# Layer norm, state-space scan, top-two expert feed-forward, product and residual

A Trainium2 kernel in raw Bass, and a series of changes to it. Each change is traced through the code, then its result is given.

The kernel loads `x` in 16 chunks of four 128-token tiles; the vector engine computes moments per chunk and releases them by chunk group, the scalar engine takes the root, and the vector engine refines it into `rstd` and `shift`. The vector, Pool and scalar engines each scale some tiles of a chunk, the sync engine stores the normalized rows, and the tensor engine transposes them for the router and for the state-space input. The vector engine picks two experts per token and builds one-hot matrices, which the tensor engine multiplies into a table from expert slots to tokens. Expert steps gather rows through that table, run a gated feed-forward with high and low weight parts, and scatter-add the weighted results, while the vector engine runs the state scan. Every cross-engine order comes from explicit counting semaphores such as `meanvar_ready`, `root_ready`, `rstd_ready`, `onehot_ready` and `xn_stored`.

## The inputs

The reference program's inputs, by name, type and shape:

~~~text
L0_attn_x: float32 [8, 1024, 256]
L0_attn_log_A: float32 [256]
L0_attn_B_w: float32 [256, 256]
L0_attn_B_b: float32 [256]
L0_attn_C_w: float32 [256, 256]
L0_attn_C_b: float32 [256]
L0_ffn_Wr: float32 [256, 8]
L0_ffn_br: float32 [8]
L0_ffn_W1: float32 [8, 256, 512]
L0_ffn_W3: float32 [8, 256, 512]
L0_ffn_W2: float32 [8, 512, 256]
~~~

## The kernel

This version passes the check below. Parts that the changes do not touch are left out, as marked.

~~~python
from contextlib import ExitStack, contextmanager
import concourse.bass as bass
from concourse import mybir
P = 128
BATCH, SEQ, D = 8, 1024, 256
E, I = 8, 512
N_STATE = 256
EPS = 1e-5
T = BATCH * SEQ
TILES = T // P
CT = 4
CHUNKS = TILES // CT
CW = CT * P
KD = D // P
ROW = D + 2
KI = I // P
KN = N_STATE // P
TW = 2 * P
EXP_TILES = 2 * T // TW + E - 1
SLOT_TILES = EXP_TILES * TW // P
SLOTS = SLOT_TILES * P
PAIRS = 2 * TILES
W_COLS = 2 * KD * I + KI * D
W3_AT, W2_AT = KD * I, 2 * KD * I
W_PARTS = ((0, KD * I), (W3_AT, KD * I), (W2_AT, KI * D))
LO_AT = W2_AT
LN_GROUPS = ((0, 2), (2, 4), (4, 8), (8, 12), (12, 14), (14, 16))
LN_GROUP = [n for n, (a, b) in enumerate(LN_GROUPS) for c in range(a, b)]
XN_HOME = CHUNKS - 2
DVE_TILES, POOL_TILES, ACT_TILES = (0,), (1,), (2, 3)
Q = 32
LOWEST = -3.0e38
XG_RING, Y_RING, OH_RING = 4, 2, 3
CB_ROWS = (0, 32)
S_BANKS = ((0, 1), (2, 3), (4, 6), (5, 7))
ZERO_PARTS = 4
BX_BEFORE, BX_AFTER = 7, 12
BATCH_TILES = 4
BATCHES = TILES // BATCH_TILES
@contextmanager
def loop(eng, start, end, step):
    with eng.Fori(0, (end - start) // step) as n:
        yield n * step + start
def build(nc, x, log_A, B_w, B_b, C_w, C_b, Wr, br, W1, W3, W2, out):
    f32, f32r, bf16, i32 = mybir.dt.float32, mybir.dt.float32r, mybir.dt.bfloat16, mybir.dt.int32
    ALU, ACT, AX = mybir.AluOpType, mybir.ActivationFunctionType, mybir.AxisListType
    x_v = x.rearrange("b (j p) d -> p (b j) d", p=P)
    out_v = out.rearrange("b (j p) d -> p (b j) d", p=P)
    xn_rows = nc.dram_tensor("xn_rows", [T + TW, ROW], f32).ap()
    xn_v = xn_rows[0:T, 0:D].rearrange("(j p) d -> p j d", p=P)
    weights_v = xn_rows[0:T, D:ROW].rearrange("(j p) k -> p j k", p=P)
    y_rows = nc.dram_tensor("y_rows", [T + TW, D], f32).ap()
    y_v = y_rows[0:T, :].rearrange("(j p) d -> p j d", p=P)
    ctx = ExitStack()
    with ctx:
        def sb(name, shape, dt, where=ctx):
            return where.enter_context(nc.sbuf_tensor(name, shape, dt))
        def sem(name):
            return ctx.enter_context(nc.semaphore(name))
# ... lines 60 to 103 left out
        def xn_of(c):
            part = h_sb[:, c * CT * D:(c + 1) * CT * D] if c < XN_HOME else scratch[:, (c - XN_HOME) * CT * D:(c - XN_HOME + 1) * CT * D]
            return part.rearrange("p (t d) -> p t d", t=CT)
# ... lines 107 to 109 left out
        def late(cols, dt=f32):
            at = cursor[0]
            cursor[0] += cols
            assert cursor[0] <= BATCH * KN * SEQ
            v = h_sb[:, at:at + cols]
            return v if dt == f32 else v.bitcast(dt)
# ... lines 116 to 131 left out
        logitsT = late(2 * CW)
        def one_hot_places(flat, tiles, cols):
            return flat[:, 0:tiles * 2 * cols].rearrange("p (n c k) -> p n c k", n=tiles, k=2)
        edge_L = one_hot_places(logitsT[:, 0:CW].bitcast(bf16), 2, P)
# ... lines 136 to 145 left out
        slot_i, part_i = t0_i[:, 0:PAIRS], t1_i[:, 0:PAIRS]
        pool_u, pool_t, pool_v = (tab[0][:, n * SLOT_TILES:n * SLOT_TILES + EXP_TILES] for n in range(3))
        bank = [ctx.enter_context(nc.psum_tensor(f"bank{n}", [P, 512], f32)) for n in range(8)]
        ps_logitsT, ps_logits = bank[6], (bank[4], bank[5], bank[7], bank[6])
# ... lines 150 to 158 left out
        A_ready = sem("A_ready")
        BwT_psum, BwT_ready = sem("BwT_psum"), sem("BwT_ready")
        stats_ready, meanvar_ready, root_ready, rstd_ready = sem("stats_ready"), sem("meanvar_ready"), sem("root_ready"), sem("rstd_ready")
        xn_dve_ready, xn_pool_ready, xn_act_ready = sem("xn_dve_ready"), sem("xn_pool_ready"), sem("xn_act_ready")
        xnT_psum, xnT_ready, router_done = sem("xnT_psum"), sem("xnT_ready"), sem("router_done")
        Wr_ready, logitsT_ready, logits_psum = sem("Wr_ready"), sem("logitsT_ready"), sem("logits_psum")
        dve_step, waits_passed = sem("dve_step"), sem("waits_passed")
        top2_ready, rank_psum, slots_ready = sem("top2_ready"), sem("rank_psum"), sem("slots_ready")
        ratio_ready, weights_ready, w_stored = sem("ratio_ready"), sem("weights_ready"), sem("w_stored")
        zeros_ready, rows_zeroed, token_step_ready = sem("zeros_ready"), sem("rows_zeroed"), sem("token_step_ready")
        edges_psum, edges_ready = sem("edges_psum"), sem("edges_ready")
        hist_psum, hist_ready, cum_psum, cum_ready = sem("hist_psum"), sem("hist_ready"), sem("cum_psum"), sem("cum_ready")
        onehot_ready, onehot_used, table_psum, tables_ready = sem("onehot_ready"), sem("onehot_used"), sem("table_psum"), sem("tables_ready")
        tiles_ready = sem("tiles_ready")
        bx_psum, bx_ready = sem("bx_psum"), sem("bx_ready")
        raw_loaded = [sem(f"raw_loaded{n}") for n in (1, 3, 2)]
        w_high = [sem(f"w_high{n}") for n in (1, 3, 2)]
        w_low = [sem(f"w_low{n}") for n in (1, 3, 2)]
        xg_loaded = [sem(f"xg_loaded{q}") for q in range(XG_RING)]
        xT_psum, xh_ready, xl_ready = sem("xT_psum"), sem("xh_ready"), sem("xl_ready")
        gate_psum, up_psum, silu_ready, h_ready = sem("gate_psum"), sem("up_psum"), sem("silu_ready"), sem("h_ready")
        hh_ready, hl_ready = sem("hh_ready"), sem("hl_ready")
        tile_done, y_low_ready, y_ready = sem("tile_done"), sem("y_low_ready"), sem("y_ready")
        slot_weighed, choice_ready = sem("slot_weighed"), sem("choice_ready")
        y_stored = [sem(f"y_stored{q}") for q in range(Y_RING)]
# ... lines 184 to 190 left out
        def h_half(g0, q):
            return h_sb[:, bass.ds(g0 * SEQ, KN * SEQ)].rearrange("p (m s) -> p m s", m=KN)[:, :, q * CW:(q + 1) * CW]
        def wait_apart(eng, semaphore, value):
            eng.wait_ge(semaphore, value)
            eng.sem_inc(waits_passed, 1)
        def w_part(n, low):
            at, cols = W_PARTS[n]
            if n == 2:
                return W_sb[:, 2 * at:2 * (at + cols)].rearrange("p (k s d) -> p k s d", k=KI, s=2)[:, :, low, :]
            return W_sb[:, low * LO_AT + at:low * LO_AT + at + cols]
        def raw_part(n):
            at, cols = W_PARTS[n]
            return raw[:, at:at + cols].rearrange("p (k d) -> p k d", k=KI) if n == 2 else raw[:, at:at + cols]
        block = ctx.enter_context(nc.Block())
        @block.sync
        def _(eng):
            def wait_xn(c):
                eng.wait_ge(xn_dve_ready, c + 1)
                eng.wait_ge(xn_pool_ready, c + 1)
                eng.wait_ge(xn_act_ready, c + 1)
            for c in range(CHUNKS):
                eng.dma_start(x_sb[:, c * CT:(c + 1) * CT, :], x_v[:, c * CT:(c + 1) * CT, :]).then_inc(x_loaded[c], 16)
            for c in range(CHUNKS):
                wait_xn(c)
                eng.dma_start(xn_v[:, c * CT:(c + 1) * CT, :], xn_of(c)).then_inc(xn_stored[c // 2], 16)
            W_v = (W1.rearrange("e (k p) i -> p e k i", p=P), W3.rearrange("e (k p) i -> p e k i", p=P),
                   W2.rearrange("e (k p) d -> p e k d", p=P))
            def zero_rows():
                eng.wait_ge(zeros_ready, 1)
                for n in range(ZERO_PARTS):
                    j = TILES // ZERO_PARTS
                    eng.dma_start(y_v[:, n * j:(n + 1) * j, :], zeros[:, 0:D].unsqueeze(1).broadcast_to([P, j, D])).then_inc(rows_zeroed, 16)
                for rows in (xn_rows, y_rows):
                    cols = rows.shape[1]
                    eng.dma_start(rows[T:T + TW, :].rearrange("(t p) d -> p t d", p=P),
                                  zeros[:, 0:cols].unsqueeze(1).broadcast_to([P, 2, cols])).then_inc(rows_zeroed, 16)
            eng.wait_ge(bx_psum, 2 * 2)
            for e in range(E):
                for n, (at, cols) in enumerate(W_PARTS):
                    if e:
                        eng.wait_ge(w_low[n], e)
# ... lines 232 to 234 left out
                    k = W_v[n].shape[2]
                    eng.dma_start(raw[:, at:at + cols].rearrange("p (k i) -> p k i", k=k), W_v[n][:, e, :, :]).then_inc(raw_loaded[n], 16)
            for n in range(3):
                eng.wait_ge(w_low[n], E)
# ... lines 239 to 242 left out
            for q in range(Y_RING):
                eng.wait_ge(y_stored[q], 32 * len(range(q, EXP_TILES, Y_RING)))
            for c in range(CHUNKS):
                eng.dma_start(yy[:, c, :].rearrange("p (t d) -> p t d", t=CT), y_v[:, c * CT:(c + 1) * CT, :]).then_inc(y_loaded[c], 16)
# ... lines 247 to 249 left out
            for n in range(2):
                at = (CHUNKS - 1) * CT + n * CT // 2
                eng.wait_ge(out_ready, 2 * CHUNKS - 1 + n)
                eng.dma_start(out_v[:, at:at + CT // 2, :], x_sb[:, at:at + CT // 2, :]).then_inc(out_stored, 16)
            eng.wait_ge(out_stored, 16 * (CHUNKS + 1))
        @block.gpsimd
        def _(eng):
            done = [0]
            def link(ins):
                done[0] += 1
                ins.then_inc(pool_step, 1)
                eng.wait_ge(pool_step, done[0])
            for m in (ident, before, edge_step):
                eng.memset(m[:, :], 0.0 if m is ident else 1.0).then_inc(pool_step, 1)
            eng.memset(ones, 1.0)
            eng.memset(eps_sb[:, :], EPS)
            eng.memset(zero_bf[:, :], 0.0)
            eng.memset(Wr_q[:, :, :], 0.0)
            eng.iota(iota_two, [[1, SLOT_TILES], [0, 2]], base=0, channel_multiplier=0, allow_small_or_imprecise_dtypes=True)
            eng.iota(iota_f, [[1, SLOT_TILES]], base=0, channel_multiplier=0, allow_small_or_imprecise_dtypes=True)
            eng.iota(token_val, [[0, 1]], base=1, channel_multiplier=1, allow_small_or_imprecise_dtypes=True)
            eng.iota(rank_desc, [[-1, E]], base=E, channel_multiplier=0, allow_small_or_imprecise_dtypes=True)
            done[0] += 3
            eng.wait_ge(pool_step, done[0])
            eng.affine_select(out=ident[:, :], in_=ident[:, :], compare_op=ALU.not_equal, fill=1.0, base=0,
                              pattern=[[-1, P]], channel_multiplier=1)
            eng.affine_select(out=edge_step, in_=edge_step, compare_op=ALU.is_gt, fill=1.0 - TILES, base=P - E,
                              pattern=[[0, 1]], channel_multiplier=-1)
            eng.affine_select(out=before, in_=before, compare_op=ALU.is_gt, fill=0.0, base=0,
                              pattern=[[1, P]], channel_multiplier=-1).then_inc(consts_ready, 1)
            for c in range(CHUNKS):
                wait_apart(eng, rstd_ready, LN_GROUP[c] + 1)
                for t in POOL_TILES:
                    last = eng.tensor_scalar(xn_of(c)[:, t, :], x_sb[:, c * CT + t, :], meanvar[:, c, t, 0:1], rstd[:, c, t:t + 1],
                                             ALU.subtract, ALU.mult)
                last.then_inc(xn_pool_ready, 1)
            eng.wait_ge(bx_psum, 2 * 3)
            eng.memset(zeros, 0.0).then_inc(zeros_ready, 1)
            eng.wait_ge(slots_ready, 1)
            eng.wait_ge(edges_psum, 1)
            tile_no = iota_f[:, 0:EXP_TILES]
            link(eng.tensor_scalar(pool_t, tile_no, starts[:, 1:2], None, ALU.is_equal))
            for e in range(2, E):
                link(eng.tensor_scalar(pool_u, tile_no, starts[:, e:e + 1], float(e), ALU.is_equal, ALU.mult))
                link(eng.tensor_tensor(pool_t, pool_t, pool_u, ALU.add))
            eng.tensor_copy(new_expert[:, :], pool_t).then_inc(tiles_ready, 1)
            eng.wait_ge(cum_psum, 1)
            link(eng.iota(trash, [[0, EXP_TILES], [P, 2]], base=T, channel_multiplier=1, allow_small_or_imprecise_dtypes=True))
            wait_apart(eng, cum_ready, 1)
            link(eng.tensor_scalar(token_step, cum, float(P), -1.0, ALU.mult, ALU.add))
            eng.tensor_tensor(token_step, token_step, trash, ALU.subtract).then_inc(token_step_ready, 1)
            def gather(i):
                for t in range(2):
                    eng.indirect_dma_start(out=xg[:, i % XG_RING, t, :], out_offset=None, in_=xn_rows,
                                           in_offset=bass.IndirectOffsetOnAxis(ap=token_idx[:, 2 * i + t:2 * i + t + 1], axis=0))\
                       .then_inc(xg_loaded[i % XG_RING], 16)
            def scatter(i):
                wait_apart(eng, y_ready, i + 1)
                if i:
                    eng.wait_ge(y_stored[(i - 1) % Y_RING], 32 * ((i - 1) // Y_RING + 1))
                for t in range(2):
                    eng.indirect_dma_start(out=y_rows,
                                           out_offset=bass.IndirectOffsetOnAxis(ap=token_idx[:, 2 * i + t:2 * i + t + 1], axis=0),
                                           in_=y_sb[:, i % Y_RING, t, :], in_offset=None, bounds_check=T + TW - 1, oob_is_err=True,
                                           compute_op=ALU.add)\
                       .then_inc(y_stored[i % Y_RING], 16)
# ... lines 316 to 318 left out
            eng.wait_ge(rows_zeroed, 16 * (ZERO_PARTS + 2))
            eng.wait_ge(bx_psum, 2 * BX_AFTER)
            eng.wait_ge(w_stored, 16)
            for i in range(XG_RING):
# ... lines 323 to 329 left out
        def _(eng):
# ... lines 331 to 334 left out
            eng.dma_start(br_sb[:, :], br.rearrange("(a e) -> a e", a=1).broadcast_to([P, E])).then_inc(small_loaded, 16)
            def keep_xnT(c):
                eng.wait_ge(xnT_psum, c + 1)
                for k in range(KD):
                    last = eng.activation(xnT[:, c, k, :], bank[c % 2 * 2 + k][:, :], ACT.Copy)
                last.then_inc(xnT_ready, 1)
            def keep_logits(g):
                eng.wait_ge(router_done, g + 1)
                if g >= 2:
                    eng.wait_ge(logits_psum, g - 1)
                eng.activation(logitsT[:, g % 2 * CW:(g % 2 + 1) * CW], ps_logitsT[:, :], ACT.Copy).then_inc(logitsT_ready, 1)
            def take_root(n):
                a, b = LN_GROUPS[n]
                eng.wait_ge(meanvar_ready, n + 1)
                eng.activation(root[:, a * CT:b * CT].rearrange("p (c t) -> p c t", t=CT), meanvar[:, a:b, :, 1], ACT.Sqrt,
                               bias=eps_sb[:, :]).then_inc(root_ready, 1)
            def scale_xn(c):
                eng.wait_ge(rstd_ready, LN_GROUP[c] + 1)
                for t in ACT_TILES:
                    last = eng.activation(xn_of(c)[:, t, :], x_sb[:, c * CT + t, :], ACT.Identity,
                                          scale=rstd[:, c, t:t + 1], bias=shift[:, c, t:t + 1])
                last.then_inc(xn_act_ready, 1)
            eng.wait_ge(consts_ready, 1)
            take_root(0)
            eng.wait_ge(BwT_psum, 1)
            eng.activation(BwT[:, :, :], bank[5][:, :].rearrange("p (k n) -> p k n", k=KD), ACT.Copy).then_inc(BwT_ready, 1)
            eng.wait_ge(small_loaded, 64)
            eng.activation(Wr_q[:, :, 0:E], Wr_sb[:, :, :], ACT.Copy).then_inc(Wr_ready, 1)
            for c in range(CHUNKS):
                scale_xn(c)
                if c:
                    keep_xnT(c - 1)
                if c + 1 < CHUNKS and LN_GROUP[c + 1] > LN_GROUP[c]:
                    take_root(LN_GROUP[c + 1])
                if c >= 7 and c % 4 == 3:
                    keep_logits(c // 4 - 1)
            keep_xnT(CHUNKS - 1)
            keep_logits(CHUNKS // 4 - 1)
            def keep_bx(c0, q, m):
                eng.wait_ge(bx_psum, 2 * (c0 + q) + m + 1)
                if q == m == 0 and c0 < XN_HOME:
                    eng.wait_ge(xn_stored[c0 // 2], 32)
                eng.activation(h_half(c0, q)[:, m, :], bank[2 * q + m][:, :], ACT.Identity,
                               bias=Bb_sb[:, m:m + 1]).then_inc(bx_ready, 1)
            for c in range(BX_BEFORE):
                if c == 2:
                    eng.wait_ge(top2_ready, 1)
                    eng.activation(weights[:, :, 1], m2, ACT.Exp).then_inc(ratio_ready, 1)
                if c == 3:
                    eng.activation(A_sb[:, :], A_sb[:, :], ACT.Sigmoid).then_inc(A_ready, 1)
                    eng.wait_ge(weights_ready, 1)
                    eng.dma_start(weights_v, weights[:, :, :], allow_slow_non_contiguous=True).then_inc(w_stored, 16)
                for m in range(KN):
                    keep_bx(c // 2 * 2, c % 2, m)
            for c in range(BX_BEFORE, BX_AFTER):
                for m in range(KN):
                    keep_bx(c // 2 * 2, c % 2, m)
            def high(n):
                eng.activation(w_part(n, 0), raw_part(n), ACT.Copy).then_inc(w_high[n], 1)
            def next_expert(i):
                return eng.value_load(new_expert[0:1, bass.ds(i, 1)], min_val=0, max_val=E - 1)
            def high_if(e, n):
                with eng.If(e > 0):
                    eng.wait_ge(raw_loaded[n], e * 16 + 16)
                    high(n)
            eng.wait_ge(table_psum, 1)
            for n in range(3):
                eng.wait_ge(raw_loaded[n], 16)
                high(n)
            for c in range(BX_AFTER, CHUNKS):
                if c == CHUNKS - 2:
                    eng.wait_ge(tables_ready, 1)
                    eng.wait_ge(tiles_ready, 1)
                for m in range(KN):
                    keep_bx(c // 2 * 2, c % 2, m)
            def x_high(i):
                eng.wait_ge(xT_psum, i + 1)
                eng.activation(xh[:, :], ps_xT[:, :], ACT.Copy).then_inc(xh_ready, 1)
            def silu(i, n):
                if not isinstance(i, int) or i:
                    eng.wait_ge(hl_ready, 2 * i + (n - 1))
                eng.wait_ge(gate_psum, 2 * i + (n + 1))
                eng.activation(hbuf[:, n * 512:(n + 1) * 512], ps_gate[n][:, :], ACT.Silu).then_inc(silu_ready, 1)
            def h_high(i, r, n):
                eng.wait_ge(h_ready, 2 * i + (n + 1))
                eng.activation(hh[:, r, n * 512:(n + 1) * 512], hbuf[:, n * 512:(n + 1) * 512], ACT.Copy).then_inc(hh_ready, 1)
            def keep_y_low(i):
                eng.wait_ge(slot_weighed, i + 1)
                for t in range(2):
                    eng.activation(y_low[:, t, :], ps_y[t][:, D:2 * D], ACT.Identity, scale=w_slot[:, bass.ds(2 * i + t, 1)]).then_inc(y_low_ready, 1)
            def keep_C():
                eng.wait_ge(c_loaded, 48)
                eng.activation(Cb_hi[CB_ROWS[1]:CB_ROWS[1] + 1, :], Cb_raw[CB_ROWS[1]:CB_ROWS[1] + 1, :], ACT.Copy).then_inc(Cb_hi_ready, 1)
                eng.wait_ge(rows_cleared, 1)
                for n in range(2):
                    eng.activation(Cb_rows[0:1, n * D:(n + 1) * D], Cb_raw[0:1, :], ACT.Copy).then_inc(Cb_ready, 1)
                eng.wait_ge(CwT_psum, 1)
                eng.activation(CwT[:, :], bank[6][:, :], ACT.Copy).then_inc(CwT_ready, 1)
            def expert_step(i, r, y=True, gate=True, xT=True):
                if y:
# ... lines 435 to 470 left out
        def _(eng):
            done = [0]
            def link(ins, between=lambda: None):
                done[0] += 1
                ins.then_inc(dve_step, 1)
                between()
                eng.wait_ge(dve_step, done[0])
            def moments(c, between):
                eng.wait_ge(x_loaded[c], 16)
                for t in range(CT):
                    last = eng.bn_stats(stats[:, c % 4, t, :], x_sb[:, c * CT + t, :])
                last.then_inc(stats_ready, 1)
                between()
                wait_apart(eng, stats_ready, c + 1)
                for t in range(CT):
                    last = eng.bn_aggr(meanvar[:, c, t, :], stats[:, c % 4, t, :])
                return last
            def invert_root(n, a, b, between):
                mean, var = meanvar[:, a:b, :, 0], meanvar[:, a:b, :, 1]
                r0, t0, t1 = (v[:, at + a * CT:at + b * CT].rearrange("p (c t) -> p c t", t=CT)
                              for v, at in ((root, 0), (newton, 0), (newton, TILES)))
                r = rstd[:, a:b, :]
                eng.wait_ge(root_ready, n + 1)
                link(eng.reciprocal(r0, r0), between)
                link(eng.scalar_tensor_tensor(out=t0, in0=var, scalar=EPS, in1=r0, op0=ALU.add, op1=ALU.mult), between)
                link(eng.scalar_tensor_tensor(out=t1, in0=t0, scalar=-0.5, in1=r0, op0=ALU.mult, op1=ALU.mult), between)
                link(eng.scalar_tensor_tensor(out=r, in0=t1, scalar=1.5, in1=r0, op0=ALU.add, op1=ALU.mult), between)
                eng.scalar_tensor_tensor(out=shift[:, a:b, :], in0=mean, scalar=-1.0, in1=r, op0=ALU.mult, op1=ALU.mult).then_inc(rstd_ready, 1)
            scaled, can_scale = [0], [0]
            def scale_one():
                if scaled[0] < can_scale[0]:
                    c = scaled[0]
                    for t in DVE_TILES:
                        last = eng.tensor_scalar(xn_of(c)[:, t, :], x_sb[:, c * CT + t, :], meanvar[:, c, t, 0:1], rstd[:, c, t:t + 1],
                                                 ALU.subtract, ALU.mult)
                    last.then_inc(xn_dve_ready, 1)
                    scaled[0] += 1
            for n, (a, b) in enumerate(LN_GROUPS):
                for c in range(a, b):
                    last = moments(c, scale_one)
                last.then_inc(meanvar_ready, 1)
                scale_one()
                invert_root(n, a, b, scale_one)
                wait_apart(eng, rstd_ready, n + 1)
                can_scale[0] = b
            while scaled[0] < CHUNKS:
                scale_one()
            def tiles(v):
                return v.rearrange("p (j e) -> p j e", e=E)
            def per_tile(v):
                return v.unsqueeze(2).broadcast_to([P, TILES, E])
            def per_expert(v):
                return v.unsqueeze(1).broadcast_to([P, TILES, E])
            T0, T1, T2, T3 = (tiles(v) for v in tab)
            eng.wait_ge(xn_stored[BATCH - 1], 32)
            eng.wait_ge(xnT_psum, CHUNKS)
            br_tiles = br_sb[:, :].unsqueeze(1).broadcast_to([P, CT * 4, E]).rearrange("p (c t) e -> p c t e", c=4)
# ... lines 528 to 533 left out
            for top, choice, left in ((m1, T1, T0), (m2, T2, T2)):
                if top is m2:
                    link(eng.scalar_tensor_tensor(out=T2, in0=T1, scalar=LOWEST, in1=T0, op0=ALU.mult, op1=ALU.add))
                link(eng.tensor_reduce(top, left, AX.X, ALU.max))
                link(eng.tensor_tensor(choice, left, per_tile(top), ALU.is_equal))
                link(eng.tensor_tensor(choice, choice, per_expert(rank_desc), ALU.mult))
                link(eng.tensor_reduce(key, choice, AX.X, ALU.max))
                link(eng.tensor_tensor(choice, per_tile(key), per_expert(rank_desc), ALU.is_equal))
# ... lines 542 to 563 left out
            link(eng.tensor_tensor(T0, T0, per_expert(base), ALU.add))
            eng.tensor_tensor(T1, T1, T3, ALU.mult).then_inc(slots_ready, 1)
            link(eng.tensor_tensor(T2, T2, T3, ALU.mult))
            by_choice = slot.rearrange("p (j k) -> p j k", k=2)
            eng.tensor_reduce(by_choice[:, :, 0], T1, AX.X, ALU.add)
            link(eng.tensor_reduce(by_choice[:, :, 1], T2, AX.X, ALU.add))
            def halves(value, value_i, part, lo, hi):
                link(eng.tensor_copy(value_i, value))
                link(eng.tensor_single_scalar(part, value_i, P - 1, ALU.bitwise_and))
                link(eng.tensor_copy(lo, part))
                link(eng.tensor_single_scalar(part, value_i, 7, ALU.logical_shift_right))
                link(eng.tensor_copy(hi, part))
            halves(slot, slot_i, part_i, slot_lo, slot_hi)
            eng.wait_ge(edges_psum, 1)
            link(eng.tensor_copy(edge, ps_edges[:, :].rearrange("p (g c) -> p g c", g=4)[:, :, 0]))
            halves(edge, edge_i, edge_part, edge_lo, edge_hi)
            def one_hots(out, index, tiles, cols):
                iota = iota_two[:, 0:2 * cols].rearrange("p (c k) -> p c k", k=2).unsqueeze(1).broadcast_to([P, tiles, cols, 2])
                two = index.rearrange("p (n k) -> p n k", k=2).unsqueeze(2).broadcast_to([P, tiles, cols, 2])
                return eng.tensor_tensor(out, iota, two, ALU.is_equal)
            def batch(b):
                r, at = b % OH_RING, slice(b * 2 * BATCH_TILES, (b + 1) * 2 * BATCH_TILES)
                if b >= OH_RING:
                    eng.wait_ge(onehot_used, b - OH_RING + 1)
                def compare_hi():
                    one_hots(R_ring[r], slot_hi[:, at], BATCH_TILES, SLOT_TILES)
                link(one_hots(L_ring[r], slot_lo[:, at], BATCH_TILES, P), compare_hi)
                flat = L_ring[r].rearrange("p n c k -> p (n c k)")
                eng.tensor_scalar(flat, flat, token_val, None, ALU.mult).then_inc(onehot_ready, 1)
            def edge_tiles():
                one_hots(edge_R, edge_hi, 2, SLOT_TILES)
            link(one_hots(edge_L, edge_lo, 2, P), edge_tiles)
            last_edges = edge_L[:, 1, :, 1]
            eng.tensor_scalar(last_edges, last_edges, edge_step, None, ALU.mult).then_inc(edges_ready, 1)
            eng.wait_ge(hist_psum, 1)
            eng.tensor_copy(hist, ps_hist[:, 0:SLOT_TILES]).then_inc(hist_ready, 1)
            batch(0)
            eng.wait_ge(cum_psum, 1)
            link(eng.tensor_tensor_scan(t0, ones[:, 0:1].broadcast_to([P, SLOT_TILES]), ps_cum[:, SLOT_TILES:2 * SLOT_TILES], 0.0, ALU.mult, ALU.add))
            link(eng.tensor_tensor(t0, t0, ps_cum[:, SLOT_TILES:2 * SLOT_TILES], ALU.subtract))
            eng.tensor_tensor(cum, t0, ps_cum[:, 0:SLOT_TILES], ALU.add).then_inc(cum_ready, 1)
            for b in range(1, BATCHES):
                batch(b)
            eng.wait_ge(token_step_ready, 1)
            eng.wait_ge(table_psum, 1)
            first, second = ps_val[:, 0:SLOT_TILES], ps_val[:, SLOT_TILES:2 * SLOT_TILES]
            link(eng.tensor_copy(val, first))
            link(eng.tensor_tensor(val, val, second, ALU.add))
            link(eng.scalar_tensor_tensor(out=t0, in0=val, scalar=1.0, in1=token_step, op0=ALU.is_ge, op1=ALU.mult))
            link(eng.tensor_tensor(val, val, trash, ALU.add))
            eng.tensor_tensor(token_idx[:, :], t0, val, ALU.add).then_inc(tables_ready, 1)
            eng.tensor_scalar(choice_of[:, :], second, 1.0, None, ALU.is_ge).then_inc(choice_ready, 1)
            def low(n):
                eng.tensor_tensor(w_part(n, 1), raw_part(n), w_part(n, 0).bitcast(f32), ALU.subtract).then_inc(w_low[n], 1)
            def next_expert(i):
                return eng.value_load(new_expert[0:1, bass.ds(i, 1)], min_val=0, max_val=E - 1)
            def low_if(e, n):
                with eng.If(e > 0):
                    eng.wait_ge(w_high[n], e + 1)
                    low(n)
            def x_low(i, q):
                eng.wait_ge(xh_ready, i + 1)
                eng.tensor_tensor(xl[:, :], ps_xT[:, :], xh[:, :].bitcast(f32), ALU.subtract).then_inc(xl_ready, 1)
                for t in range(2):
                    at = bass.ds(2 * i + t, 1)
                    last = eng.scalar_tensor_tensor(out=w_slot[:, at], in0=xg[:, q, t, D + 1:D + 2], scalar=choice_of[:, at],
                                                    in1=xg[:, q, t, D:D + 1], op0=ALU.mult, op1=ALU.add)
                last.then_inc(slot_weighed, 1)
            def mul_up(i, n):
                eng.wait_ge(silu_ready, 2 * i + (n + 1))
                eng.wait_ge(up_psum, 2 * i + (n + 1))
                half = hbuf[:, n * 512:(n + 1) * 512]
                eng.tensor_tensor(half, half, ps_up[n][:, :], ALU.mult).then_inc(h_ready, 1)
            def h_low(i, r, n):
                cols = slice(n * 512, (n + 1) * 512)
                eng.wait_ge(hh_ready, 2 * i + (n + 1))
                eng.tensor_tensor(hl[:, r, cols], hbuf[:, cols], hh[:, r, cols].bitcast(f32), ALU.subtract).then_inc(hl_ready, 1)
            def add_y(i, r, stored):
                for t in range(2):
                    eng.wait_ge(y_low_ready, 2 * i + (t + 1))
                    if stored is not None and t == 0:
                        eng.wait_ge(y_stored[r], stored)
                    last = eng.scalar_tensor_tensor(out=y_sb[:, r, t, :], in0=ps_y[t][:, 0:D], scalar=w_slot[:, bass.ds(2 * i + t, 1)],
                                                    in1=y_low[:, t, :], op0=ALU.mult, op1=ALU.add)
                last.then_inc(y_ready, 1)
            def expert_step(i, n, stored=None, w2=True, gate=True, xT=True):
                r = n % 2
                if w2:
# ... lines 652 to 677 left out
            def step_and_scan(i0, n, **how):
                expert_step(i0 + n, n, **how)
                h_b = h_sb[:, bass.ds(i0 * (KN * SEQ // 4), KN * SEQ)]
                at = n * CW
                if n % 2:
                    eng.wait_ge(scan_done, i0 + n)
                eng.tensor_tensor_scan(h_b[:, at:at + CW], A_sb[:, n // 2:n // 2 + 1].broadcast_to([P, CW]),
                                       h_b[:, at:at + CW], h_b[:, at - 1:at] if n % 2 else 0.0,
                                       ALU.mult, ALU.add).then_inc(scan_done, 1)
            for n in range(4):
                step_and_scan(0, n, w2=n > 0, stored=32 if n == 3 else None)
# ... lines 689 to 710 left out
            def apply(c):
                eng.wait_ge(g_ready, c + 1)
                for n, b in enumerate(S_BANKS[c % len(S_BANKS)]):
                    two = yy[:, c, n * 512:(n + 1) * 512]
                    eng.wait_ge(s_psum, 2 * c + n + 1)
                    eng.tensor_tensor(two, two, bank[b][:, :], ALU.mult).then_inc(u_ready, 1)
            def add_x(c, n):
                eng.wait_ge(u_ready, 2 * c + n + 1)
                x_g = x_sb[:, c * CT + n * CT // 2:c * CT + (n + 1) * CT // 2, :].rearrange("p t d -> p (t d)")
                eng.tensor_tensor(x_g, yy[:, c, n * 512:(n + 1) * 512], x_g, ALU.add).then_inc(out_ready, 1)
# ... lines 721 to 728 left out
        def _(eng):
# ... lines 730 to 735 left out
            def transpose_xn(c):
                eng.wait_ge(xn_dve_ready, c + 1)
                eng.wait_ge(xn_pool_ready, c + 1)
                eng.wait_ge(xn_act_ready, c + 1)
                if c >= 2:
                    eng.wait_ge(xnT_ready, c - 1)
                for k in range(KD):
                    for t in range(CT):
                        last = eng.transpose(bank[c % 2 * 2 + k][:, t * P:(t + 1) * P], xn_of(c)[:, t, k * P:(k + 1) * P], ident[:, :])
                last.then_inc(xnT_psum, 1)
            def router(g):
                eng.wait_ge(xnT_ready, 4 * g + 4)
                if g:
                    eng.wait_ge(logitsT_ready, g)
                for k in range(KD):
                    for q in range(4):
                        last = eng.matmul(ps_logitsT[q * Q:(q + 1) * Q, :], Wr_q[:, k, :], xnT[:, 4 * g + q, k, :],
                                          start=k == 0, stop=k == KD - 1)
                last.then_inc(router_done, 1)
            def transpose_logits(g):
                eng.wait_ge(logitsT_ready, g + 1)
                for t in range(CT):
                    at = g % 2 * CW + t * P
                    last = eng.transpose(ps_logits[g][:, t * P:(t + 1) * P], logitsT[:, at:at + P], ident[:, :])
                last.then_inc(logits_psum, 1)
# ... lines 761 to 771 left out
            transpose_logits(CHUNKS // 4 - 1)
            def make_bx(c, q, reused, between=lambda n: None):
                for m in range(KN):
                    if reused:
                        eng.wait_ge(bx_ready, 2 * c + m - 3)
                    for k in range(KD):
                        last = eng.matmul(bank[2 * q + m][:, :], BwT[:, k, m * P:(m + 1) * P],
                                          xnT[:, bass.ds(c, 1), k, :].rearrange("p a c -> p (a c)"), start=k == 0, stop=k == KD - 1)
                        if k < KD - 1:
                            between(m * KD + k)
                    last.then_inc(bx_psum, 1)
                    between(m * KD + KD - 1)
# ... lines 784 to 793 left out
            last.then_inc(edges_psum, 1)
            for c in range(5, BX_BEFORE):
                make_bx(c, c % 2, True)
            eng.wait_ge(edges_ready, 1)
            for g in range(4):
                last = eng.matmul(ps_hist[:, 0:SLOT_TILES], edge_L[:, g // 2, :, g % 2], edge_R[:, g // 2, :, g % 2], start=g == 0, stop=g == 3)
            last.then_inc(hist_psum, 1)
            eng.matmul(ps_val[:, 0:2 * SLOT_TILES], zero_bf[:, 0:P], zero_bf[:, :], start=True, stop=False)
            eng.wait_ge(hist_ready, 1)
            eng.matmul(ps_cum[:, 0:SLOT_TILES], before, hist, start=True, stop=False)
            eng.matmul(ps_cum[:, 0:SLOT_TILES], ident[:, :], hist, start=False, stop=True)
            eng.matmul(ps_cum[:, SLOT_TILES:2 * SLOT_TILES], ones, hist, start=True, stop=True).then_inc(cum_psum, 1)
            def invert(b):
                eng.wait_ge(onehot_ready, b + 1)
                for n in range(BATCH_TILES):
                    for k in range(2):
                        last = eng.matmul(ps_val[:, k * SLOT_TILES:(k + 1) * SLOT_TILES], L_ring[b % OH_RING][:, n, :, k],
                                          R_ring[b % OH_RING][:, n, :, k], start=False, stop=False)
                last.then_inc(onehot_used, 1)
            for c in range(BX_BEFORE, BX_AFTER):
                def some_batches(n):
                    at, of = (c - BX_BEFORE) * KN * KD + n, (BX_AFTER - BX_BEFORE) * KN * KD
                    for b in range(at * BATCHES // of, (at + 1) * BATCHES // of):
                        invert(b)
                make_bx(c, c % 2, True, between=some_batches)
            eng.matmul(ps_val[:, 0:2 * SLOT_TILES], zero_bf[:, 0:P], zero_bf[:, :], start=False, stop=True).then_inc(table_psum, 1)
            for c in range(BX_AFTER, CHUNKS):
                make_bx(c, c % 2, True)
            def transpose_x(r, loaded):
                eng.wait_ge(xg_loaded[r], loaded)
                for k in range(KD):
                    for t in range(2):
                        last = eng.transpose(ps_xT[:, k * TW + t * P:k * TW + (t + 1) * P], xg[:, r, t, k * P:(k + 1) * P], ident[:, :])
                last.then_inc(xT_psum, 1)
            def product(o, w_at, done):
                for m in range(KI):
                    part = o[m // 2][:, m % 2 * TW:(m % 2 + 1) * TW]
                    for k in range(KD):
                        at = w_at + k * I + m * P
                        high, low = W_sb[:, at:at + P], W_sb[:, LO_AT + at:LO_AT + at + P]
                        x_h, x_l = xh[:, k * TW:(k + 1) * TW], xl[:, k * TW:(k + 1) * TW]
                        eng.matmul(part, high, x_h, start=k == 0, stop=False)
                        eng.matmul(part, low, x_h, start=False, stop=False)
                        last = eng.matmul(part, high, x_l, start=False, stop=k == KD - 1)
                    if m % 2:
                        last.then_inc(done, 1)
            def gate(i, first=False):
                if not first:
                    eng.wait_ge(silu_ready, 2 * i)
                eng.wait_ge(xl_ready, i + 1)
                product(ps_gate, 0, gate_psum)
            def up(i, first=False):
                if not first:
                    eng.wait_ge(h_ready, 2 * i)
                    eng.wait_ge(hl_ready, 2 * i)
                product(ps_up, W3_AT, up_psum)
# ... lines 850 to 864 left out
            def transpose_C():
                eng.wait_ge(c_loaded, 48)
                for m in range(KN):
                    for k in range(KD):
                        last = eng.transpose(bank[6][:, m * D + k * P:m * D + (k + 1) * P], Cw_raw[:, k, m * P:(m + 1) * P], ident[:, :])
                last.then_inc(CwT_psum, 1)
# ... lines 871 to 894 left out
            def states_out(c):
                h_g = h_half(c // 2 * 2, c % 2)
                for n, b in enumerate(S_BANKS[c % len(S_BANKS)]):
                    if c >= len(S_BANKS):
                        eng.wait_ge(u_ready, 2 * (c - len(S_BANKS)) + n + 1)
                    eng.matmul(bank[b][:, :], pick[:, :], Cb_rows[:, :], start=True, stop=False)
                    for t in range(2 * n, 2 * n + 2):
                        o = bank[b][:, (t % 2) * D:(t % 2 + 1) * D]
                        for m in range(KN):
                            last = eng.matmul(o, h_g[:, m, t * P:(t + 1) * P], CwT[:, m * D:(m + 1) * D],
                                              start=False, stop=t % 2 == 1 and m == KN - 1)
                    last.then_inc(s_psum, 1)
# ... lines 907 to 910 left out
_INS = ["L0_attn_x", "L0_attn_log_A", "L0_attn_B_w", "L0_attn_B_b", "L0_attn_C_w", "L0_attn_C_b",
        "L0_ffn_Wr", "L0_ffn_br", "L0_ffn_W1", "L0_ffn_W3", "L0_ffn_W2"]
def kernel(**inputs):
# ... lines 914 to 918 left out
    for name in _INS:
        a = np.ascontiguousarray(inputs[name])
        arrays[name] = a
        args.append(nc.dram_tensor(name, a.shape, mybir.dt.from_np(a.dtype), kind="ExternalInput").ap())
    out = nc.dram_tensor("out", [BATCH, SEQ, D], mybir.dt.float32, kind="ExternalOutput").ap()
# ... lines 924 to 926 left out
~~~

## The check

Each version is built for the chip and then run in the instruction-level simulator with its race detector on. The run must end, and the outputs must be finite and agree with the reference within bounds. A version can fail by a data race (a PSUM bank conflict among them), a semaphore race, a deadlock, NaN or inf, wrong values, a read of memory that it has not written, or a refusal by the build. The simulator fills memory that was never written with NaN and refuses most reads of bytes that still belong to an earlier tile.

## Change 1, to the kernel above

~~~diff
--- before.py
+++ after.py
@@ -24,10 +24,10 @@
 W3_AT, W2_AT = KD * I, 2 * KD * I
 W_PARTS = ((0, KD * I), (W3_AT, KD * I), (W2_AT, KI * D))
 LO_AT = W2_AT
-LN_GROUPS = ((0, 2), (2, 4), (4, 8), (8, 12), (12, 14), (14, 16))
+LN_GROUPS = ((0, 1), (1, 2)) + tuple((c, c + 2) for c in range(2, CHUNKS, 2))
 LN_GROUP = [n for n, (a, b) in enumerate(LN_GROUPS) for c in range(a, b)]
 XN_HOME = CHUNKS - 2
-DVE_TILES, POOL_TILES, ACT_TILES = (0,), (1,), (2, 3)
+DVE_TILES, POOL_TILES, ACT_TILES = ((0,), (0,)), ((1,), (1,)), (2, 3)
 Q = 32
 LOWEST = -3.0e38
 XG_RING, Y_RING, OH_RING = 4, 2, 3
@@ -279,7 +279,7 @@
                               pattern=[[1, P]], channel_multiplier=-1).then_inc(consts_ready, 1)
             for c in range(CHUNKS):
                 wait_apart(eng, rstd_ready, LN_GROUP[c] + 1)
-                for t in POOL_TILES:
+                for t in POOL_TILES[c % 2]:
                     last = eng.tensor_scalar(xn_of(c)[:, t, :], x_sb[:, c * CT + t, :], meanvar[:, c, t, 0:1], rstd[:, c, t:t + 1],
                                              ALU.subtract, ALU.mult)
                 last.then_inc(xn_pool_ready, 1)
@@ -355,17 +355,20 @@
                                           scale=rstd[:, c, t:t + 1], bias=shift[:, c, t:t + 1])
                 last.then_inc(xn_act_ready, 1)
             eng.wait_ge(consts_ready, 1)
+            eng.activation(shift[:, CHUNKS - 1, CT - 1:CT], eps_sb[:, :], ACT.Sqrt)
             take_root(0)
+            scale_xn(0)
+            take_root(1)
             eng.wait_ge(BwT_psum, 1)
             eng.activation(BwT[:, :, :], bank[5][:, :].rearrange("p (k n) -> p k n", k=KD), ACT.Copy).then_inc(BwT_ready, 1)
             eng.wait_ge(small_loaded, 64)
             eng.activation(Wr_q[:, :, 0:E], Wr_sb[:, :, :], ACT.Copy).then_inc(Wr_ready, 1)
-            for c in range(CHUNKS):
+            for c in range(1, CHUNKS):
                 scale_xn(c)
-                if c:
-                    keep_xnT(c - 1)
-                if c + 1 < CHUNKS and LN_GROUP[c + 1] > LN_GROUP[c]:
-                    take_root(LN_GROUP[c + 1])
+                keep_xnT(c - 1)
+                n = LN_GROUP[c]
+                if c == LN_GROUPS[n][0] and n + 1 < len(LN_GROUPS):
+                    take_root(n + 1)
                 if c >= 7 and c % 4 == 3:
                     keep_logits(c // 4 - 1)
             keep_xnT(CHUNKS - 1)
@@ -498,13 +501,20 @@
                 eng.scalar_tensor_tensor(out=shift[:, a:b, :], in0=mean, scalar=-1.0, in1=r, op0=ALU.mult, op1=ALU.mult).then_inc(rstd_ready, 1)
             scaled, can_scale = [0], [0]
             def scale_one():
+                while scaled[0] < can_scale[0] and not DVE_TILES[scaled[0] % 2]:
+                    scaled[0] += 1
                 if scaled[0] < can_scale[0]:
                     c = scaled[0]
-                    for t in DVE_TILES:
+                    for t in DVE_TILES[c % 2]:
                         last = eng.tensor_scalar(xn_of(c)[:, t, :], x_sb[:, c * CT + t, :], meanvar[:, c, t, 0:1], rstd[:, c, t:t + 1],
                                                  ALU.subtract, ALU.mult)
-                    last.then_inc(xn_dve_ready, 1)
+                    if DVE_TILES[c % 2]:
+                        last.then_inc(xn_dve_ready, 1)
                     scaled[0] += 1
+            def finish_group(n):
+                invert_root(n, *LN_GROUPS[n], scale_one)
+                wait_apart(eng, rstd_ready, n + 1)
+                can_scale[0] = LN_GROUPS[n][1]
             for n, (a, b) in enumerate(LN_GROUPS):
                 for c in range(a, b):
                     last = moments(c, scale_one)
~~~

The change splits LN_GROUPS more finely, indexes DVE_TILES and POOL_TILES by chunk parity, adds an early Sqrt into shift, issues scale_xn(0) and later take_root calls sooner, and defines finish_group. Two things are to be checked: whether the early write to shift[:, CHUNKS - 1, CT - 1:CT] is ordered before invert_root's write there, and whether the waits on meanvar_ready, rstd_ready and xnT_psum form no cycle.

The early Sqrt runs behind `eng.wait_ge(consts_ready, 1)` and writes one column of chunk 15. The other writer of that column is `invert_root` for group 8, chunks 14 and 15, behind `eng.wait_ge(root_ready, n + 1)`, a count of 9. Each `take_root` adds one, so the ninth increment is `take_root(8)`, queued behind the early Sqrt. The Trainium skill's PSUM page gives the scalar queue as strict FIFO, with engine-attached updates fired on completion; `last.then_inc` in `scale_xn` rests on the same rule. The early write is over before the vector engine replaces it.

`scale_xn(0)` needs `rstd_ready` 1, and `take_root(1)` needs only `moments(1)`, which the vector engine issues after group 0. In the loop, `take_root(n + 1)` stands at the first chunk of group n. Ahead of it, `scale_xn(c)` needs `invert_root` of group n, and `keep_xnT(c - 1)` needs a chunk of group n - 1. `scale_one` scales that chunk during the moments of group n. Each of these waits names work issued earlier, so they form no circle.

Verdict: it passes the check.

Result: the version passed the check.

## Change 2, on top of change 1

~~~diff
--- before.py
+++ after.py
@@ -355,7 +355,7 @@
                                           scale=rstd[:, c, t:t + 1], bias=shift[:, c, t:t + 1])
                 last.then_inc(xn_act_ready, 1)
             eng.wait_ge(consts_ready, 1)
-            eng.activation(shift[:, CHUNKS - 1, CT - 1:CT], eps_sb[:, :], ACT.Sqrt)
+            eng.activation(root[:, 0:1], eps_sb[:, :], ACT.Sqrt)
             take_root(0)
             scale_xn(0)
             take_root(1)
@@ -518,11 +518,14 @@
             for n, (a, b) in enumerate(LN_GROUPS):
                 for c in range(a, b):
                     last = moments(c, scale_one)
-                last.then_inc(meanvar_ready, 1)
+                    if c == b - 1:
+                        last.then_inc(meanvar_ready, 1)
+                    if c == a and n >= 2:
+                        finish_group(n - 1)
+                if n == 0:
+                    finish_group(0)
                 scale_one()
-                invert_root(n, a, b, scale_one)
-                wait_apart(eng, rstd_ready, n + 1)
-                can_scale[0] = b
+            finish_group(len(LN_GROUPS) - 1)
             while scaled[0] < CHUNKS:
                 scale_one()
             def tiles(v):
~~~

The change points the early Sqrt at root[:, 0:1] and makes the vector engine finish most groups after the next group's first moments call. Two things are to be checked: whether the write to root[:, 0:1] is ordered against take_root(0), which writes the same column, and whether the deferred finish_group calls and the take_root order leave root_ready and rstd_ready free of a circular wait.

`LN_GROUPS[0]` is `(0, 1)`, so `take_root(0)` writes `root[:, 0:4]`, while the new Sqrt writes `root[:, 0:1]`. Both run on the scalar engine and both write column 0. The new Sqrt carries no increment. Between the two stands only `eng.wait_ge(meanvar_ready, n + 1)`, which the vector engine raises after `moments(0)`; that call waits on `x_loaded[0]` and `stats_ready`, and neither depends on the scalar engine. Nothing therefore establishes that the first write has completed when the second starts, and FIFO issue alone is not completion. The race detector refuses this write after write. The Trainium skill's VectorE page reports stale data for a read after a write on one engine, not for two writes, so the breach is of the check's rule.

`finish_group(m)` waits for `take_root(m)`, whose `meanvar_ready` count m + 1 is raised before that call. For m of 2 and above, the scalar engine first needs `rstd_ready` m, given by `finish_group(m - 1)`. This place has no circle, but column 0 of `root` stays unordered.

Verdict: it fails with a data race.

Result: the version failed with a data race.

~~~text
RaceCondition: Single-core race (core 0)
WRITE(xnT) without proper synchronization with prior op WRITE(xnT) which is Activation instruction #6, but this WRITE is only synchronized with Activation instructions through #0.
Prior Instruction I-1572 : ACT Activation wait:S[consts_ready]>=1 out=[dt.float32@xnT_set+15872:[[16384, 128], [1, 1]]] in=[dt.float32@eps_sb_set:[[1, 128], [1, 1]], 0, 1, 0] func=ActivationFunctionType.Sqrt 
Current Instruction I-1574 : ACT Activation wait:S[meanvar_ready]>=1 out=[dt.float32@xnT_set+15872:[[16384, 128], [1, 4]]] in=[dt.float32@meanvar_set+1:[[128, 128], [2, 4]], dt.float32@eps_sb_set:[[1, 128], [1, 1]], 1, 0] func=ActivationFunctionType.Sqrt  update:S[root_ready]++1
~~~

## Change 3, to the kernel above

~~~diff
--- before.py
+++ after.py
@@ -168,6 +168,7 @@
         zeros_ready, rows_zeroed, token_step_ready = sem("zeros_ready"), sem("rows_zeroed"), sem("token_step_ready")
         edges_psum, edges_ready = sem("edges_psum"), sem("edges_ready")
         hist_psum, hist_ready, cum_psum, cum_ready = sem("hist_psum"), sem("hist_ready"), sem("cum_psum"), sem("cum_ready")
+        onehot_compared, onehot_hi_ready = sem("onehot_compared"), sem("onehot_hi_ready")
         onehot_ready, onehot_used, table_psum, tables_ready = sem("onehot_ready"), sem("onehot_used"), sem("table_psum"), sem("tables_ready")
         tiles_ready = sem("tiles_ready")
         bx_psum, bx_ready = sem("bx_psum"), sem("bx_ready")
@@ -386,8 +387,15 @@
                     eng.dma_start(weights_v, weights[:, :, :], allow_slow_non_contiguous=True).then_inc(w_stored, 16)
                 for m in range(KN):
                     keep_bx(c // 2 * 2, c % 2, m)
+            def scale_one_hots(b):
+                r = b % OH_RING
+                eng.wait_ge(onehot_compared, b + 1)
+                eng.activation(L_ring[r].rearrange("p n c k -> p (n c k)"), L_ring[r].rearrange("p n c k -> p (n c k)"), ACT.Copy,
+                               scale=token_val).then_inc(onehot_ready, 1)
             for c in range(BX_BEFORE, BX_AFTER):
                 for m in range(KN):
+                    for b in range(((c - BX_BEFORE) * KN + m) * BATCHES // (KN * (BX_AFTER - BX_BEFORE)), ((c - BX_BEFORE) * KN + m + 1) * BATCHES // (KN * (BX_AFTER - BX_BEFORE))):
+                        scale_one_hots(b)
                     keep_bx(c // 2 * 2, c % 2, m)
             def high(n):
                 eng.activation(w_part(n, 0), raw_part(n), ACT.Copy).then_inc(w_high[n], 1)
@@ -585,11 +593,8 @@
                 r, at = b % OH_RING, slice(b * 2 * BATCH_TILES, (b + 1) * 2 * BATCH_TILES)
                 if b >= OH_RING:
                     eng.wait_ge(onehot_used, b - OH_RING + 1)
-                def compare_hi():
-                    one_hots(R_ring[r], slot_hi[:, at], BATCH_TILES, SLOT_TILES)
-                link(one_hots(L_ring[r], slot_lo[:, at], BATCH_TILES, P), compare_hi)
-                flat = L_ring[r].rearrange("p n c k -> p (n c k)")
-                eng.tensor_scalar(flat, flat, token_val, None, ALU.mult).then_inc(onehot_ready, 1)
+                one_hots(L_ring[r], slot_lo[:, at], BATCH_TILES, P).then_inc(onehot_compared, 1)
+                one_hots(R_ring[r], slot_hi[:, at], BATCH_TILES, SLOT_TILES).then_inc(onehot_hi_ready, 1)
             def edge_tiles():
                 one_hots(edge_R, edge_hi, 2, SLOT_TILES)
             link(one_hots(edge_L, edge_lo, 2, P), edge_tiles)
@@ -805,6 +810,7 @@
             eng.matmul(ps_cum[:, SLOT_TILES:2 * SLOT_TILES], ones, hist, start=True, stop=True).then_inc(cum_psum, 1)
             def invert(b):
                 eng.wait_ge(onehot_ready, b + 1)
+                eng.wait_ge(onehot_hi_ready, b + 1)
                 for n in range(BATCH_TILES):
                     for k in range(2):
                         last = eng.matmul(ps_val[:, k * SLOT_TILES:(k + 1) * SLOT_TILES], L_ring[b % OH_RING][:, n, :, k],
~~~

The change moves the multiplication of L_ring by token_val from the vector engine to a scalar-engine Copy, with new semaphores onehot_compared and onehot_hi_ready. Two things are to be checked: whether the waits in scale_one_hots, keep_bx, batch, invert and make_bx form no cycle, and whether a Copy with scale=token_val, in place on L_ring, is accepted and gives the product that tensor_scalar gave.

Number the ten `(c, m)` steps of chunks 7 to 11 as s = 0 to 9. Before its `keep_bx`, scalar step s scales all batches below 16(s + 1)//10. Before the matching `bx_psum`, the tensor engine inverts batches below 16(2s + 1)//20, which is never more, so `keep_bx` can be served. `batch(b)` waits for `invert(b - 3)`. For every b scaled in step s, that inversion falls within tensor steps up to s - 1. Those steps ask for `bx_ready` of at most s + 10, while s + 14 are already given, and their one-hots were scaled in earlier scalar steps. No cycle exists. `invert` waits for both halves, and `onehot_used` gates reuse of both.

The Trainium skill's activation-table page lets `scale` be a per-partition SBUF pointer whichever function is read. The `iota` gives `token_val` the values 1 to 128, and the one-hots are 0 or 1. The products are whole numbers up to 128, exact in bf16 and fp32. Input and output are the same pattern, each element going onto itself, after `onehot_compared` orders the comparison's write.

Verdict: it passes the check.

Result: the version passed the check.

## Change 4, on top of change 1

~~~diff
--- before.py
+++ after.py
@@ -27,6 +27,7 @@
 LN_GROUPS = ((0, 1), (1, 2)) + tuple((c, c + 2) for c in range(2, CHUNKS, 2))
 LN_GROUP = [n for n, (a, b) in enumerate(LN_GROUPS) for c in range(a, b)]
 XN_HOME = CHUNKS - 2
+STORE_ORDER = (*range(8), *range(XN_HOME, CHUNKS), *range(8, XN_HOME))
 DVE_TILES, POOL_TILES, ACT_TILES = ((0,), (0,)), ((1,), (1,)), (2, 3)
 Q = 32
 LOWEST = -3.0e38
@@ -518,11 +519,14 @@
             for n, (a, b) in enumerate(LN_GROUPS):
                 for c in range(a, b):
                     last = moments(c, scale_one)
-                last.then_inc(meanvar_ready, 1)
+                    if c == b - 1:
+                        last.then_inc(meanvar_ready, 1)
+                    if c == a and n >= 2:
+                        finish_group(n - 1)
+                if n == 0:
+                    finish_group(0)
                 scale_one()
-                invert_root(n, a, b, scale_one)
-                wait_apart(eng, rstd_ready, n + 1)
-                can_scale[0] = b
+            finish_group(len(LN_GROUPS) - 1)
             while scaled[0] < CHUNKS:
                 scale_one()
             def tiles(v):
~~~

The change defines STORE_ORDER and makes the vector engine finish most groups after the first moments call of the following group. Two things are to be checked: whether meanvar_ready rises once per group, with finish_group called once per group in order, and whether the scalar engine's waits in take_root and scale_xn can always be met while invert_root waits on root_ready.

`LN_GROUPS` has nine groups. The increment of `meanvar_ready` now sits under `if c == b - 1`, which holds for one chunk per group, so it rises nine times. `finish_group(0)` runs under `n == 0`. For n from 2 to 8 the first chunk calls `finish_group(n - 1)`, giving groups 1 to 7, and `finish_group(len(LN_GROUPS) - 1)` gives group 8. That is nine calls in order, each after its own group's last `moments`.

`finish_group(m)` waits for `root_ready` m + 1, which is `take_root(m)`. Its `meanvar_ready` count is already raised. For m = 1 the scalar engine needs only `scale_xn(0)` before it, thus `rstd_ready` 1 from `finish_group(0)`. For m of 2 and above, `take_root(m)` stands at the first chunk of group m - 1. `scale_xn` there needs `rstd_ready` m from `finish_group(m - 1)`. `keep_xnT(c - 1)` needs a chunk of group m - 2, which became scalable in `finish_group(m - 2)` and is scaled by the `scale_one` calls between that call and `finish_group(m)`. All these precede the waiting call, so the waits are met.

Verdict: it passes the check.

Result: the version passed the check.
